# A change to a kernel

A Trainium2 kernel in Tile. Each change is traced through the code before it is run; then its result is given, and at the end why.

## The inputs

From the reference program:

~~~python
kernel_name = 'mk_macaron_d4_jaxref_r8_7e680e'
~~~

The reference program's inputs, by name, type and shape:

~~~text
L0_attn_x: float32 [4, 1024, 128]
L0_attn_Wq: float32 [128, 128]
L0_attn_Wk: float32 [128, 128]
L0_attn_Wv: float32 [128, 128]
L0_attn_Wfc: float32 [128, 128]
L0_ffn_router_w: float32 [8, 128]
L0_ffn_w1: float32 [8, 512, 128]
L0_ffn_b1: float32 [8, 512]
L0_ffn_w2: float32 [8, 128, 512]
L0_ffn_b2: float32 [8, 128]
L1_attn_w_qkv: float32 [128, 384]
L1_attn_w_out: float32 [128, 128]
L1_attn_b_out: float32 [128]
L1_ffn_w_gate: int32 [384, 128]
L1_ffn_w_up: int32 [384, 128]
L1_ffn_w_down: int32 [128, 384]
L2_attn_Wq: float32 [128, 128]
L2_attn_bq: float32 [128]
L2_attn_Wk: float32 [128, 128]
L2_attn_bk: float32 [128]
L2_attn_Wv: float32 [128, 128]
L2_attn_bv: float32 [128]
L2_attn_gamma: float32 []
L2_ffn_router_w: float32 [128, 8]
L2_ffn_router_b: float32 [8]
L2_ffn_w1: float32 [8, 128, 512]
L2_ffn_b1: float32 [8, 512]
L2_ffn_w2: float32 [8, 512, 128]
L2_ffn_b2: float32 [8, 128]
L3_attn_time_maa_x: float32 [128]
L3_attn_time_maa_w: float32 [128]
L3_attn_time_maa_k: float32 [128]
L3_attn_time_maa_v: float32 [128]
L3_attn_time_maa_r: float32 [128]
L3_attn_time_maa_g: float32 [128]
L3_attn_time_maa_w1: float32 [128, 160]
L3_attn_time_maa_w2: float32 [5, 32, 128]
L3_attn_time_decay: float32 [128]
L3_attn_time_decay_w1: float32 [128, 64]
L3_attn_time_decay_w2: float32 [64, 128]
L3_attn_time_faaaa: float32 [16, 8]
L3_attn_W_r: float32 [128, 128]
L3_attn_W_k: float32 [128, 128]
L3_attn_W_v: float32 [128, 128]
L3_attn_W_g: float32 [128, 128]
L3_attn_W_o: float32 [128, 128]
L3_attn_ln_gamma: float32 [128]
L3_attn_ln_beta: float32 [128]
L3_ffn_W_r: float32 [128, 128]
L3_ffn_W_k: float32 [128, 128]
L3_ffn_W_v: float32 [128, 128]
L3_ffn_mu_r: float32 [128]
L3_ffn_mu_k: float32 [128]
~~~

## The kernel

This version passes the check below. Parts that the changes do not touch are left out, as marked.

~~~python
import math
from contextlib import ExitStack
import numpy as np
import concourse.bass as bass
import concourse.tile as tile
from concourse import mybir
from concourse._compat import with_exitstack
F32 = mybir.dt.float32
I32 = mybir.dt.int32
AF = mybir.ActivationFunctionType
ALU = mybir.AluOpType
AX = mybir.AxisListType
P = 128
B, S, D = 4, 1024, 128
NH, HD = 16, 8
NE, FC = 8, 4
NT = S // P
HALF = 512
GROUP = 2
GT = GROUP * NT
SLOTS = P
BLOCKS = (GT * P * 2 + NE * (SLOTS - 1)) // SLOTS
MOE_W = 2 * FC * P + FC + D
HIDC = 3
LN_EPS = 1e-5
GN_EPS = 1e-5 * 64
L2_EPS = 1e-6
STAGES = ("l0", "l1_attn", "l2", "l3")
def _pack(items):
    cols = []
    for _, a in items:
        a = np.asarray(a)
        a = a.reshape(a.shape[0], -1)
        if a.shape[0] < P:
            a = np.concatenate([a, np.zeros((P - a.shape[0], a.shape[1]), a.dtype)], 0)
        cols.append(a)
    return np.ascontiguousarray(np.concatenate(cols, 1))
def _where(items):
    at, out = 0, {}
    for name, a in items:
        shape = np.shape(a)
        n = int(np.prod(shape[1:]))
        out[name] = (at, n, shape)
        at += n
    return out
# ... lines 46 to 50 left out
    c0 = [
        ("ident", np.eye(P, dtype=f)),
        ("mean", np.full((P, P), 1.0 / P, f)),
        ("rev", np.broadcast_to((8 - n8).astype(f), (P, 8))),
        ("below", (p[:, None] < p[None, :]).astype(f)),
        ("ones", np.ones((P, P), f)),
# ... lines 57 to 76 left out
    c3 = [
        ("sums", (h[:, None, None] == np.arange(32) - NH * turned).astype(f)),
        ("vrows", ((p % 32)[:, None, None] == NH * turned + h).astype(f)),
        ("bonus", (h[:, None] == p % NH).astype(f)),
        ("gcenter", np.eye(P, dtype=f) - (p[:, None] % NH == p % NH).astype(f) / HD),
        ("gmean", (p[:, None] % NH == n16).astype(f) / HD),
    ]
    return {"c0": c0, "c1": c1, "c2": c2, "c3": c3}
def _col(v):
    return np.asarray(v).reshape(-1, 1)
def _moe_pack(w1, w2, b1, b2):
    w2 = w2.reshape(FC, P, NE, D).transpose(1, 2, 0, 3).reshape(P, NE, FC * D)
    b1 = b1.reshape(NE, FC, P).transpose(2, 0, 1)
    return np.concatenate([w1, w2, b1, np.broadcast_to(b2, (P, NE, D))], 2)
def _packs(i):
    bc = np.broadcast_to
# ... lines 93 to 98 left out
    wv = i["L0_attn_Wv"].T.reshape(D, NH, HD).transpose(0, 2, 1).reshape(D, D)
# ... lines 100 to 143 left out
    at = np.arange(P)
# ... lines 145 to 167 left out
class Macaron:
    def __init__(self, ctx, tc, x, out, packs, where):
        self.tc, self.nc = tc, tc.nc
        self.x, self.out, self.packs, self.where = x, out, packs, where
        pool = lambda name, bufs, **k: ctx.enter_context(tc.tile_pool(name=name, bufs=bufs, **k))
        self.res = pool("res", 1)
        self.wpool = pool("weights", 1)
        self.n = 0
    def name(self, s):
        self.n += 1
        return f"{s}_{self.n}"
    def t(self, pool, shape, tag, dtype=F32, **k):
        return pool.tile(shape, dtype, tag=tag, name=self.name(tag), **k)
    def psum(self, name, bufs):
        return self.tc.tile_pool(name=self.name(name), bufs=bufs, space=bass.MemoryType.PSUM, reuse_waits="tile")
    def mm(self, out, lhsT, rhs, start=True, stop=True):
        self.nc.tensor.matmul(out, lhsT, rhs, start=start, stop=stop)
    def load(self, name, pool=None, tag=None, pieces=1):
        src = self.packs[name]
        n = src.shape[1]
        sb = self.t(pool or self.wpool, [P, n], tag or name, dtype=src.dtype)
# ... lines 189 to 193 left out
        for part, (at, size, shape) in self.where[name].items():
# ... lines 195 to 199 left out
    def add_half(self, b, c, o):
        X = self.X[b]
        self.nc.vector.scalar_tensor_tensor(X[:, c], o, 0.5, X[:, c], ALU.mult, ALU.add)
    def centered(self, w, n):
        p = self.t(self.side, [P, HALF], "bank")[:, 0:n]
        self.mm(p, self.c0["center"], w)
        out = self.t(self.res, [P, n], "cw", bufs=4)
        self.nc.scalar.copy(out, p)
        return out
    def scales(self, pool, wp, sq, tag):
        var = self.t(pool, [P, NT], "bank")
        for i in range(NT):
            self.mm(var[:, i : i + 1], sq[:, i * P : (i + 1) * P], self.c0["mean"][:, 0:1])
        std = self.t(wp, [P, NT], tag + "std")
        self.nc.scalar.activation(std, var, AF.Sqrt, bias=self.eps_ln)
        r = self.t(wp, [P, NT], tag + "rstd")
        self.nc.vector.reciprocal(r, std)
        return r
    def route(self, ps, wp, m, batches, out):
        nc, c0 = self.nc, self.c0
        v = nc.vector
        mark = "abcd"[batches[0]]
        one = lambda shape, tag, dtype=F32: self.t(wp, shape, tag + mark, dtype, bufs=1)
        bank = lambda shape: self.t(ps, list(shape), "bank")
        rows = self.tc.dram_tile([GT * P, D], F32, name=self.name("rows"))
        L = one([P, GT, NE], "g_l")
        for n, b in enumerate(batches):
            X = self.X[b]
# ... lines 228 to 252 left out
        wide = lambda a: a.to_broadcast(full)
        rev = wide(c0["rev"].unsqueeze(1))
        pick = one([P, 2, GT, NE], "g_pick")
        at = one(full, "g_at")
        def top(L, n):
            top = small(f"g_m{n}")
            v.tensor_reduce(top, L, AX.X, ALU.max)
            v.tensor_tensor(at, L, wide(top), ALU.is_equal)
            v.tensor_tensor(at, at, rev, ALU.mult)
            first = small(f"g_f{n}")
            v.tensor_reduce(first, at, AX.X, ALU.max)
            v.tensor_tensor(pick[:, n], at, wide(first), ALU.is_equal)
            return top
# ... lines 266 to 276 left out
        tiles = counts[:, 1, :]
        upto = one([P, NE, GT], "g_upto")
        v.tensor_tensor_scan(upto.rearrange("p e i -> p (e i)"), c0["ones"], tiles, 0.0, ALU.mult, ALU.add)
        of = one([P, NE, 1], "g_of")
        v.tensor_reduce(of, tiles.rearrange("p (e i) -> p e i", i=GT), AX.X, ALU.add)
        sq = [P, NE, GT]
# ... lines 283 to 286 left out
        ends = one([P, NE, 1], "g_ends")
# ... lines 288 to 295 left out
        mine = one(all_, "g_mine")
        v.tensor_tensor(mine, pick, upto.rearrange("p e i -> p i e").unsqueeze(1).to_broadcast(all_), ALU.mult)
        slot = one([P, 2 * GT, 1], "g_slot", I32)
# ... lines 299 to 303 left out
        lane, col = one([P, 2 * GT, 1], "g_lane"), one([P, 2 * GT, 1], "g_col")
# ... lines 305 to 308 left out
        past = one(sh, "g_past")
# ... lines 310 to 322 left out
        held = bank((P, BLOCKS))
# ... lines 324 to 327 left out
            v.tensor_tensor(lanes, c0["lane"].unsqueeze(1).to_broadcast(sh), lane[:, c].to_broadcast(sh), ALU.is_equal)
# ... lines 329 to 348 left out
        out.update(rows=rows, source=source, target=target, expert=expert, p1=p1, p2=p2)
        yield 2
    def experts(self, ps, wp, weights, func, plan):
        nc = self.nc
        SP = mybir.EngineType.SP
        rows, source, target, expert = (plan[k] for k in ("rows", "source", "target", "expert"))
        res = plan["res"] = self.tc.dram_tile([2 * GT * P + BLOCKS * P, D], F32, name=self.name("res"))
        group = self.name("scatter")
        at = lambda ap: bass.IndirectOffsetOnAxis(ap=ap, axis=0)
        bank = lambda shape: self.t(ps, list(shape), "bank")
        def down(k, w, h):
            o = bank((P, D))
            for fc in range(FC):
                self.mm(o, h[:, fc, :], w[:, (FC + fc) * P : (FC + fc + 1) * P], start=fc == 0, stop=fc == FC - 1)
            y = self.t(wp, [P, D], "e_y", bufs=6)
            nc.vector.tensor_tensor(y, o, w[:, MOE_W - D :], ALU.add)
            ins = nc.gpsimd.indirect_dma_start(
                out=res[:, :], out_offset=at(target[:, k : k + 1]), in_=y, in_offset=None
            )
            self.tc.declare_no_dep(ins.ins, group=group, reason="the slots of a group have rows of their own")
            self.tc.add_to_no_dep_group(group, ins.ins)
# ... lines 370 to 382 left out
            nc.tensor.transpose(tp, xg, self.c0["ident"])
# ... lines 384 to 395 left out
        yield 1
    def combine(self, ps, wp, batches, plan):
        nc = self.nc
        for n, b in enumerate(batches):
# ... lines 400 to 412 left out
                    nc.tensor.transpose(tp[:, j, :], y[1][:, i, :], self.c0["ident"])
                self.add_half(b, slice(h * HALF, (h + 1) * HALF), tp.rearrange("p i t -> p (i t)"))
            yield 6
    def l0_attn(self, ps, wp, m, b):
        nc = self.nc
        v = nc.vector
        X = self.X[b]
        scale = 1.0 / math.sqrt(HD)
        bank = lambda shape=(P, HALF): self.t(ps, list(shape), "bank")
        sq = self.t(wp, [P, S], "sq", bufs=1)
# ... lines 423 to 429 left out
        def projected(i):
            pq = bank((P, 3 * D))
            self.mm(pq, X[:, i * P : (i + 1) * P], m["wqkvc"])
            qkv = self.t(wp, [P, 3, D], "qkv", bufs=3)
            nc.scalar.mul(qkv.rearrange("p a b -> p (a b)"), pq, r[:, i : i + 1])
            return qkv
# ... lines 436 to 449 left out
        def summed(qkv, ex):
            sm = self.t(wp, [P, NH, 1], "sm")
            v.tensor_reduce(sm, ex, AX.X, ALU.add)
            v.reciprocal(sm, sm)
            values = qkv[:, 2, :].rearrange("p (d t) -> p d t", d=HD)
            sh = [P, NH, HD, NH]
            pv = self.t(wp, sh, "prod", bufs=3)
            v.tensor_tensor(pv, ex.unsqueeze(2).to_broadcast(sh), values.unsqueeze(1).to_broadcast(sh), ALU.mult)
            o = self.t(wp, [P, NH, HD], "o")
            v.tensor_reduce(o, pv, AX.X, ALU.add)
            v.tensor_tensor(o, o, sm.to_broadcast([P, NH, HD]), ALU.mult)
            return o.rearrange("p h d -> p (h d)")
# ... lines 462 to 474 left out
            nc.tensor.transpose(oT, o, self.c0["ident"])
# ... lines 476 to 482 left out
    def l1_weights(self):
        nc = self.nc
        with self.tc.tile_pool(name="l1int", bufs=1) as ip:
            raw = self.load("l1f", ip)
            out = {}
            for k, r in raw.items():
                out[k] = self.t(self.wpool, [P, HIDC, P], f"l1f_{k}")
                flat = r if len(r.shape) == 2 else r.rearrange("p a b -> p (a b)")
                nc.vector.tensor_scalar(
                    out[k].rearrange("p a b -> p (a b)"), flat, float(np.float32(1.0 / 127.0)), None, ALU.mult
                )
        return out
    def l1_ffn(self, ps, wp, m, b):
        nc, c0 = self.nc, self.c0
        X = self.X[b]
        bank = lambda shape=(P, HALF): self.t(ps, list(shape), "bank")
        halves = [slice(h * HALF, (h + 1) * HALF) for h in range(2)]
        sq, xc = self.t(wp, [P, S], "sq", bufs=1), self.t(wp, [P, S], "xc", bufs=1)
# ... lines 501 to 529 left out
    def l1_attn(self, m, c1):
        nc = self.nc
        scale = HD ** -0.5
        LEAD, RING = 11, 4
        v = nc.vector
        PE = mybir.EngineType.PE
        with ExitStack() as ctx:
            enter = ctx.enter_context
            wp = enter(self.tc.tile_pool(name="l1a", bufs=2))
# ... lines 539 to 554 left out
            ons, dense = {}, {}
            def project(w, x):
                o = two()
                for h in range(2):
                    self.mm(o[:, h * HALF : (h + 1) * HALF], w, x[:, h * HALF : (h + 1) * HALF])
                return o
            def prepare(b):
                c, X = self.c0, self.X[b]
                cen = project(c["center"], X)
# ... lines 564 to 599 left out
            def spread(n):
                b, g4 = n // 4, n % 4
                for tag, to in (("qd", qz), ("kd", kz)):
                    for g in range(4):
                        at, of = 32 * g + 1, (4 * g4 + g) * HD
                        nc.sync.dma_start(out=to[n % RING][at : at + HD, :], in_=dense[b, tag][of : of + HD, :])
                nc.gpsimd.tensor_copy(
                    va[n % RING][:, :, :, 1 : 1 + HD],
                    dense[b, "vd"][:, :, 32 * g4 : 32 * g4 + 32].rearrange("p t (h d) -> p t h d", d=HD),
                )
            def greatest(unit, pair, nm):
                n, (c, it, h) = unit // 16, (unit // 8, unit % 8 // 2, unit % 2)
                at = (c % 2 * 4 + it) * P
                s = two((P, 2, HALF))
                for j in range(2):
                    rows = slice(64 * pair + 32 * j, 64 * pair + 32 * j + 32)
                    self.mm(s[:, j, :], qz[n % RING][rows, at : at + P], kz[n % RING][rows, h * HALF : (h + 1) * HALF])
                v.tensor_reduce(nm[:, it, h, 2 * pair : 2 * pair + 2], s, AX.X, ALU.max, negate=True)
            def shifted(chunk, nm, qm):
                top = tops[chunk % 2]
                v.tensor_tensor(top[:, :, :, 0], nm[:, :, 0, :], nm[:, :, 1, :], ALU.min)
                yield
                tp = two((P, HALF))
                for i in range(4):
                    nc.tensor.transpose(
                        tp[:, i * P : (i + 1) * P], top[:, i].rearrange("p g r -> p (g r)"), self.c0["ident"]
                    )
                at = chunk % 2 * HALF
                v.tensor_tensor(qm, qz[chunk // 2 % RING][:, at : at + HALF], tp, ALU.add)
                yield
            def scores(unit, pair, qm, es):
                n, jt = unit // 16, unit % 8
                for j in range(2):
                    g = 2 * pair + j
                    rows = slice(32 * g, 32 * g + 32)
                    s = self.t(p2, [P, HALF], "s")
                    self.mm(s, kz[n % RING][rows, jt * P : (jt + 1) * P], qm[rows, :])
                    es[g] = self.t(wp, [P, HALF], "e", bufs=10)
                    nc.scalar.activation(es[g], s, AF.Exp, scale=scale)
            def values(unit, o, es, half):
                n, jt = unit // 16, unit % 8
                c = slice(half * HALF // 2, (half + 1) * HALF // 2)
                for g in range(4):
                    self.mm(
                        o[32 * g : 32 * g + 32, c], va[n % RING][:, jt, g, :], es[g][:, c],
                        start=jt == 0 and half == 0, stop=jt == NT - 1 and half == 1,
                    )
            def normalized(chunk, o):
# ... lines 648 to 667 left out
                if g4 == 3:
# ... lines 669 to 681 left out
                    X = self.X[b]
# ... lines 683 to 720 left out
    def l2_decay(self, ps, wp, m, c2):
        nc = self.nc
        v = nc.vector
        one = lambda shape, tag: self.t(wp, shape, tag, bufs=1)
        gp = one([P, 8], "gp")
# ... lines 726 to 728 left out
        G = one([P, P], "G")
# ... lines 730 to 739 left out
    def l2_attn(self, ps, wp, m, decay, b):
        nc, c0 = self.nc, self.c0
        v = nc.vector
        X = self.X[b]
        gp, G, grow = decay
        bank = lambda shape=(P, HALF): self.t(ps, list(shape), "bank")
        halves = [slice(h * HALF, (h + 1) * HALF) for h in range(2)]
        sq, xc = self.t(wp, [P, S], "sq", bufs=1), self.t(wp, [P, S], "xc", bufs=1)
# ... lines 748 to 754 left out
        xn, q, k = (self.t(wp, [P, S], tag, bufs=1) for tag in ("xn", "q", "k"))
# ... lines 756 to 773 left out
        for i in range(NT):
            c = slice(i * P, (i + 1) * P)
            kvp = bank((P, 2 * D))
            self.mm(kvp, xn[:, c], m["wkv"])
            kv = self.t(wp, [P, 3 * D], "kv", bufs=3)
            v.tensor_tensor(kv[:, 0 : 2 * D], m["bkv"], kvp, ALU.add)
            nc.vector.memset(kv[:, 2 * D :], 1.0)
            ks = self.t(wp, [P, D], "ks", bufs=3)
            v.tensor_scalar(ks, kv[:, 0:D], 0.0, G[:, P - 1 : P], ALU.max, ALU.mult)
            ap = bank((P, P))
            self.mm(ap, k[:, c], q[:, i, :])
# ... lines 785 to 787 left out
            for j in range(2):
                self.mm(nd[:, j, :], kv[:, (1 + j) * D : (2 + j) * D], at, stop=state is None)
                if state is not None:
                    self.mm(nd[:, j, :], state[:, j * D : (j + 1) * D], qs[:, i, :], start=False)
            if i < NT - 1:
                sp = bank((P, 2 * D))
                self.mm(sp, ks, kv[:, D:])
                new = self.t(wp, [P, 2 * D], "state", bufs=3)
                if state is None:
                    v.tensor_copy(new, sp)
                else:
                    v.scalar_tensor_tensor(new, state, gp[:, 7:8], sp, ALU.mult, ALU.add)
                state = new
            den = self.t(wp, [P, P], "den", bufs=3)
            v.tensor_scalar(den, nd[:, 1, :], L2_EPS, None, ALU.add)
            v.reciprocal(den, den)
            y = self.t(wp, [P, P], "y")
            v.tensor_tensor(y, den, nd[:, 0, :], ALU.mult)
            v.tensor_tensor(X[:, c], X[:, c], y, ALU.add)
            yield 5
    def normed(self, ps, wp, b, h, before):
        nc, c0 = self.nc, self.c0
        x = self.X[b][:, h * HALF : (h + 1) * HALF]
        cen = self.t(ps, [P, HALF], "bank")
        self.mm(cen, c0["center"], x)
        sq, xc = self.t(wp, [P, HALF], "n_sq", bufs=1), self.t(wp, [P, HALF], "n_xc", bufs=1)
        nc.scalar.activation(sq, cen, AF.Square)
        nc.scalar.copy(xc, cen)
        var = self.t(ps, [P, 4], "bank")
        for i in range(4):
            self.mm(var[:, i : i + 1], sq[:, i * P : (i + 1) * P], c0["mean"][:, 0:1])
        std, r = self.t(wp, [P, 4], "n_std"), self.t(wp, [P, 4], "n_r")
        nc.scalar.activation(std, var, AF.Sqrt, bias=self.eps_ln)
        nc.vector.reciprocal(r, std)
        bc = self.t(ps, [P, 4, P], "bank")
        for i in range(4):
            self.mm(bc[:, i, :], r[:, i : i + 1].to_broadcast([P, P]), c0["ident"])
        xn = self.t(wp, [P, HALF + 1], "xn")
        if before is None:
            nc.gpsimd.memset(xn[:, 0:1], 0.0)
        else:
            nc.gpsimd.tensor_copy(xn[:, 0:1], before[:, HALF:])
        nc.vector.tensor_tensor(xn[:, 1:], xc, bc.rearrange("p i t -> p (i t)"), ALU.mult)
        return xn
    def l3_ffn_weights(self, m):
        v, t = self.nc.vector, lambda n, tag: self.t(self.res, [P, n], tag)
        out = {}
        for k in "rk":
            rest = t(1, f"rest_{k}")
            v.tensor_scalar(rest, m["mu" + k], -1.0, 1.0, ALU.mult, ALU.add)
            for part, by in (("now", m["mu" + k]), ("past", rest)):
                out[part + k] = t(P, f"{part}_{k}")
                v.tensor_scalar(out[part + k], m["w" + k], by, None, ALU.mult)
        out["wv"] = t(P, "half_wv")
        v.tensor_scalar(out["wv"], m["wv"], 0.5, None, ALU.mult)
        return out
    def l3_ffn(self, ps, wp, m, b):
        nc = self.nc
        bank = lambda: self.t(ps, [P, HALF], "bank")
        xn = None
        for h in range(2):
            X = self.X[b][:, h * HALF : (h + 1) * HALF]
            xn = self.normed(ps, wp, b, h, xn)
            yield 3
            x, xp = xn[:, 1:], xn[:, 0:HALF]
            def mixed(k):
                o = bank()
                self.mm(o, m["now" + k], x, stop=False)
                self.mm(o, m["past" + k], xp, start=False)
                return o
            r, k, y = (self.t(wp, [P, HALF], tag, bufs=1) for tag in ("r", "k", "y"))
            k2 = self.t(wp, [P, HALF], "kv")
            nc.scalar.activation(k, mixed("k"), AF.Relu)
            nc.scalar.activation(k2, k, AF.Square)
            nc.scalar.activation(r, mixed("r"), AF.Sigmoid)
            yield 4
            o = bank()
            self.mm(o, m["wv"], k2)
            nc.vector.tensor_tensor(y, r, o, ALU.mult)
            nc.gpsimd.tensor_tensor(X, X, y, ALU.add)
            yield 2
    def l3_time_weights(self, m):
        v, t = self.nc.vector, lambda tag: self.t(self.res, [P, P], tag)
        out = dict(m)
        for k in ("lng", "lnb"):
            out["o" + k] = t("wo_" + k)
            v.tensor_scalar(out["o" + k], m["wo"], m[k], None, ALU.mult)
        return out
    def l3_time(self, ps, wave, wp, m, c3, b):
        nc = self.nc
        v, act, pool = nc.vector, nc.scalar.activation, nc.gpsimd
        bank = lambda shape=(P, HALF): self.t(ps, list(shape), "bank")
        four = lambda: [self.t(wave, [P, HALF], "wave") for _ in range(4)]
        one = lambda tag, rows=P, bufs=1: self.t(wp, [rows, HALF], tag, bufs=bufs)
        xn = carry = None
        for h in range(2):
            X = self.X[b][:, h * HALF : (h + 1) * HALF]
            xn = self.normed(ps, wp, b, h, xn)
            yield 3
            x, xp = xn[:, 1:], xn[:, 0:HALF]
            xx, xxx = one("xx"), one("xxx")
            pool.tensor_tensor(xx, xp, x, ALU.subtract)
            v.scalar_tensor_tensor(xxx, xx, m["maa"][:, 0:1], x, ALU.mult, ALU.add)
            lo, hi = one("lo"), one("hi", 32)
            lp = bank()
            self.mm(lp, m["w1"][:, 0:P], xxx)
            act(lo, lp, AF.Tanh)
            hp = bank((32, HALF))
            self.mm(hp, m["w1"][:, P : P + 32], xxx)
            act(hi, hp, AF.Tanh)
            yield 4
            mp = four()
            for f in range(4):
                rows = slice(32 * f, 32 * f + 32)
                self.mm(mp[f], m["w2"][rows, :], lo[rows, :])
            def mixed(f, mp):
                t = one("mix", bufs=3)
                v.scalar_tensor_tensor(t, mp, m["maa"][:, f + 1 : f + 2], xx, ALU.add, ALU.mult)
                pool.tensor_tensor(t, t, x, ALU.add)
                return t
            def project(w, x_in, rows=P):
                o = bank((rows, HALF))
                self.mm(o, w, x_in)
                return o
            dt, wdec, k, r, g, vals = one("dt", 64), one("wdec"), one("k"), one("r"), one("g"), one("vals")
            act(dt, project(m["dw1"], mixed(0, mp[0]), 64), AF.Tanh)
            nc.scalar.copy(k, project(m["wk"], mixed(1, mp[1])))
            yield 3
            act(wdec, project(m["dw2"], dt), AF.Exp, bias=m["td"])
            act(wdec, wdec, AF.Exp, scale=-1.0)
            nc.scalar.copy(vals, project(m["wv"], mixed(2, mp[2])))
            nc.scalar.copy(r, project(m["wr"], mixed(3, mp[3])))
            yield 3
            gp = bank()
            self.mm(gp, m["w2l"], hi)
            act(g, project(m["wg"], mixed(4, gp)), AF.Silu)
            ruk, y = one("ruk"), one("y")
            v.scalar_tensor_tensor(ruk, r, m["u"], k, ALU.mult, ALU.mult)
            v.tensor_tensor(y, vals, project(c3["bonus"], ruk), ALU.mult)
            yield 3
            acc = bank()
            last, carry = carry, self.t(wp, [P, HD], "carry")
            for w in range(2):
                vb = four()
                for q in range(4):
                    rows = slice(32 * q, 32 * q + 32)
                    self.mm(vb[q], c3["vrows"][rows, w, :], vals[rows, :])
                zs = []
                for q in range(4):
                    j = 4 * w + q
                    kv = one("kv", bufs=2)
                    v.tensor_tensor(kv, k, vb[q], ALU.mult)
                    st = self.t(wp, [P, HALF + 1], "st", bufs=3)
                    if last is None:
                        pool.memset(st[:, 0:1], 0.0)
                    else:
                        pool.tensor_copy(st[:, 0:1], last[:, j : j + 1])
                    v.tensor_tensor_scan(
                        st[:, 1:], wdec, kv, 0.0 if last is None else last[:, j : j + 1], ALU.mult, ALU.add
                    )
                    if h == 0:
                        pool.tensor_copy(carry[:, j : j + 1], st[:, HALF:])
                    z = one("z", bufs=6)
                    pool.tensor_tensor(z, st[:, 0:HALF], r, ALU.mult)
                    zs.append(z)
                    yield 2
                for q in range(4):
                    self.mm(acc[32 * q : 32 * q + 32, :], c3["sums"][:, w, :], zs[q], start=w == 0, stop=w == 1)
            v.tensor_tensor(y, y, acc, ALU.add)
            cen = project(c3["gcenter"], y)
            yc, sq = one("yc"), one("sq")
            act(sq, cen, AF.Square)
            nc.scalar.copy(yc, cen)
            var = bank((P, 4, NH))
            for i in range(4):
                self.mm(var[:, i, :], sq[:, i * P : (i + 1) * P], c3["gmean"])
            std, rs = self.t(wp, [P, 4, NH], "gstd"), self.t(wp, [P, 4, NH], "grs")
            act(std, var, AF.Sqrt, bias=self.eps_gn)
            v.reciprocal(rs, std)
            wide = self.t(wp, [P, 4, HD, NH], "gwide", bufs=1)
            nc.scalar.copy(wide, rs.unsqueeze(2).to_broadcast([P, 4, HD, NH]))
            yield 3
            bc = bank((P, 4, P))
            for i in range(4):
                self.mm(bc[:, i, :], wide[:, i].rearrange("p j h -> p (j h)"), self.c0["ident"])
            v.tensor_tensor(yc, yc, bc.rearrange("p i t -> p (i t)"), ALU.mult)
            pool.tensor_tensor(yc, yc, g, ALU.mult)
            o = bank()
            self.mm(o, m["olnb"], g, stop=False)
            self.mm(o, m["olng"], yc, start=False)
            v.tensor_tensor(X, X, o, ALU.add)
            yield 3
    def lanes(self, *lanes):
        lanes = [list(lane) for lane in lanes]
        clock, active, done = [0.0] * len(lanes), [None] * len(lanes), set()
        while any(lanes) or any(active):
            ready = []
            for n, lane in enumerate(lanes):
                if active[n] is None and lane and done.issuperset(lane[0][1]):
                    name, _, start = lane.pop(0)
                    active[n] = (name, start())
                    clock[n] = max(clock[n], min([clock[o] for o in range(len(lanes)) if o != n and active[o]] or [0]))
                if active[n]:
                    ready.append((clock[n], n))
            _, n = min(ready)
            cost = next(active[n][1], None)
            if cost is None:
                done.add(active[n][0])
                active[n] = None
            else:
                clock[n] += cost
    def macaron(self, name, moe, func, first, middle, last):
        weights, (side, main), wp = self.packs[name + "m"], (self.side, self.main), self.fp
        halves = [range(g, g + GROUP) for g in range(0, B, GROUP)]
        A, Z = halves
        plans = {}
        def task(kind, ps, n, half):
            plan = plans.setdefault((n, half), {})
            start = {
                "route": lambda: self.route(ps, wp, moe, half, plan),
                "experts": lambda: self.experts(ps, wp, weights, func, plan),
                "combine": lambda: self.combine(ps, wp, half, plan),
            }[kind]
            return lambda: (yield from start())
        key = lambda kind, n, half: f"{kind}{n}{half[0]}"
        t = lambda kind, ps, n, half, *after: (key(kind, n, half), after, task(kind, ps, n, half))
        by = lambda what, half: [f"{what}{b}" for b in half]
        front = [[(f"first{b}", (), lambda b=b: first(b)) for b in half] if first else [] for half in halves]
        before = [by("first", half) if first else [] for half in halves]
# ... lines 1017 to 1032 left out
    def run(self, stages):
        nc = self.nc
        self.X = []
        self.c0 = self.load("c0")
        for b in range(B):
            X = self.t(self.res, [P, S], f"x{b}")
# ... lines 1039 to 1042 left out
        self.eps_gn = self.t(self.res, [P, 1], "eps_gn")
# ... lines 1044 to 1050 left out
        def weights(name):
            if name not in have:
                have[name] = self.l1_weights() if name == "l1f" else self.load(name, tag=tags.get(name))
            return have[name]
        sb = lambda name, bufs=2, **k: self.tc.tile_pool(name=name, bufs=bufs, reuse_waits="tile", **k)
        for n, name in enumerate(stages):
# ... lines 1057 to 1059 left out
            if name in ("l0", "l2"):
                with self.psum("main", 4) as self.main, self.psum("side", 4) as self.side, sb(name + "moe") as self.fp:
                    moe = dict(weights(name + "s"))
                    moe["rwc"] = self.centered(moe["rw"], NE)
                    with ExitStack() as right:
                        enter = lambda name, bufs=2: right.enter_context(sb(name, bufs, side="right"))
                        l1f = lambda p: lambda b: self.l1_ffn(self.side, p, weights("l1f"), b)
                        m = dict(weights(name + "a"))
                        if name == "l0":
                            m["wqkvc"] = self.centered(m["wqkv"], 3 * D)
                            pa, pf = enter("l0a"), enter("l1f0")
                            attn = lambda b: self.l0_attn(self.side, pa, m, b)
                            self.macaron("l0", moe, AF.Gelu, None, attn, l1f(pf))
                        else:
                            pa, pf = enter("l2a"), enter("l1f1")
                            decay = self.l2_decay(self.side, pa, m, weights("c2"))
                            attn = lambda b: self.l2_attn(self.side, pa, m, decay, b)
                            self.macaron("l2", moe, AF.Relu, l1f(pf), attn, None)
            elif name == "l1_attn":
                with sb("ln1") as self.lnp:
                    self.l1_attn(weights("l1a"), weights("c1"))
            else:
                f, t, c3 = self.l3_ffn_weights(weights("l3f")), self.l3_time_weights(weights("l3a")), weights("c3")
                with ExitStack() as ctx:
                    wave = ctx.enter_context(self.psum("wave", 4))
                    def lane(name, side, batches):
                        ps, wp = ctx.enter_context(self.psum(name, 2)), ctx.enter_context(sb(name, side=side))
                        for b in batches:
                            yield f"ffn{b}0", (), lambda b=b: self.l3_ffn(ps, wp, f, b)
                            yield f"time{b}", (), lambda b=b: self.l3_time(ps, wave, wp, t, c3, b)
                            yield f"ffn{b}1", (), lambda b=b: self.l3_ffn(ps, wp, f, b)
                    self.lanes(lane("even", "left", range(0, B, 2)), lane("odd", "right", range(1, B, 2)))
        for b in range(B):
            nc.sync.dma_start(out=self.out[:, b * S : (b + 1) * S], in_=self.X[b])
@with_exitstack
def macaron_kernel(ctx: ExitStack, tc: tile.TileContext, x, out, packs, where, stages=STAGES):
    Macaron(ctx, tc, x, out, packs, where).run(stages)
def _build(inputs, stages=STAGES):
    import concourse.bacc as _bacc
    inputs = {k: np.asarray(v) for k, v in inputs.items()}
    nc = _bacc.Bacc("TRN2", target_bir_lowering=False, num_devices=1)
    arrays, packs, where = {}, {}, {}
    def given(name, a):
        arrays[name] = a
        return nc.dram_tensor(name, a.shape, mybir.dt.from_np(a.dtype), kind="ExternalInput").ap()
    x = given("in_x_dram", np.ascontiguousarray(inputs["L0_attn_x"].reshape(B * S, D).T))
    for name, items in _packs(inputs).items():
        packs[name] = given(f"in_{name}_dram", _pack(items))
        where[name] = _where(items)
    out = nc.dram_tensor("out_0_dram", (D, B * S), F32, kind="ExternalOutput").ap()
    with tile.TileContext(nc) as tc:
        macaron_kernel(tc, x, out, packs, where, stages)
    return nc, arrays
def kernel(**inputs):
    from concourse.bass_utils import run_bass_kernel_spmd as _run
    nc, arrays = _build(inputs)
    r = _run(nc, [arrays], core_ids=[0])
    got = r.results[0]["out_0_dram"]
    return np.ascontiguousarray(got.T).reshape(B, S, D)
~~~

## The check

Each version is built for the chip and then run in the instruction-level simulator with its race detector on. The run must end, and the outputs must be finite and agree with the reference within bounds. A version can fail by a data race, a semaphore race, a deadlock, NaN or inf, wrong values, a read of memory that it has not written, or a refusal by the build. The simulator fills memory that was never written with NaN and refuses most reads of bytes that still belong to an earlier tile. Tile gives a tile its slot at its first write; tiles of one tag take their slots in the order in which the code first writes them, while other ready work may be reordered; a deadlock over slots is found when the kernel is built.

## Change 1, to the kernel above

~~~diff
--- before.py
+++ after.py
@@ -805,67 +805,64 @@
             v.tensor_tensor(y, den, nd[:, 0, :], ALU.mult)
             v.tensor_tensor(X[:, c], X[:, c], y, ALU.add)
             yield 5
-    def normed(self, ps, wp, b, h, before):
+    def normed(self, ps, tmp, wp, b, h, before):
         nc, c0 = self.nc, self.c0
         x = self.X[b][:, h * HALF : (h + 1) * HALF]
         cen = self.t(ps, [P, HALF], "bank")
         self.mm(cen, c0["center"], x)
-        sq, xc = self.t(wp, [P, HALF], "n_sq", bufs=1), self.t(wp, [P, HALF], "n_xc", bufs=1)
+        sq, xc = self.t(tmp, [P, HALF], "n_sq"), self.t(tmp, [P, HALF], "n_xc")
         nc.scalar.activation(sq, cen, AF.Square)
         nc.scalar.copy(xc, cen)
         var = self.t(ps, [P, 4], "bank")
         for i in range(4):
             self.mm(var[:, i : i + 1], sq[:, i * P : (i + 1) * P], c0["mean"][:, 0:1])
-        std, r = self.t(wp, [P, 4], "n_std"), self.t(wp, [P, 4], "n_r")
+        std, r = self.t(tmp, [P, 4], "n_std"), self.t(tmp, [P, 4], "n_r")
         nc.scalar.activation(std, var, AF.Sqrt, bias=self.eps_ln)
         nc.vector.reciprocal(r, std)
         bc = self.t(ps, [P, 4, P], "bank")
         for i in range(4):
             self.mm(bc[:, i, :], r[:, i : i + 1].to_broadcast([P, P]), c0["ident"])
-        xn = self.t(wp, [P, HALF + 1], "xn")
+        xn = self.t(wp, [P, HALF + 1], "xn", bufs=3)
         if before is None:
-            nc.gpsimd.memset(xn[:, 0:1], 0.0)
+            nc.vector.memset(xn[:, 0:1], 0.0)
         else:
-            nc.gpsimd.tensor_copy(xn[:, 0:1], before[:, HALF:])
+            nc.scalar.copy(xn[:, 0:1], before[:, HALF:])
         nc.vector.tensor_tensor(xn[:, 1:], xc, bc.rearrange("p i t -> p (i t)"), ALU.mult)
         return xn
     def l3_ffn_weights(self, m):
         v, t = self.nc.vector, lambda n, tag: self.t(self.res, [P, n], tag)
-        out = {}
+        out = dict(m)
         for k in "rk":
-            rest = t(1, f"rest_{k}")
-            v.tensor_scalar(rest, m["mu" + k], -1.0, 1.0, ALU.mult, ALU.add)
-            for part, by in (("now", m["mu" + k]), ("past", rest)):
-                out[part + k] = t(P, f"{part}_{k}")
-                v.tensor_scalar(out[part + k], m["w" + k], by, None, ALU.mult)
+            out["rest" + k] = t(1, f"rest_{k}")
+            v.tensor_scalar(out["rest" + k], m["mu" + k], -1.0, 1.0, ALU.mult, ALU.add)
         out["wv"] = t(P, "half_wv")
         v.tensor_scalar(out["wv"], m["wv"], 0.5, None, ALU.mult)
         return out
-    def l3_ffn(self, ps, wp, m, b):
+    def l3_ffn(self, ps, tmp, wp, m, b, h, seen):
         nc = self.nc
         bank = lambda: self.t(ps, [P, HALF], "bank")
-        xn = None
-        for h in range(2):
-            X = self.X[b][:, h * HALF : (h + 1) * HALF]
-            xn = self.normed(ps, wp, b, h, xn)
-            yield 3
-            x, xp = xn[:, 1:], xn[:, 0:HALF]
-            def mixed(k):
-                o = bank()
-                self.mm(o, m["now" + k], x, stop=False)
-                self.mm(o, m["past" + k], xp, start=False)
-                return o
-            r, k, y = (self.t(wp, [P, HALF], tag, bufs=1) for tag in ("r", "k", "y"))
-            k2 = self.t(wp, [P, HALF], "kv")
-            nc.scalar.activation(k, mixed("k"), AF.Relu)
-            nc.scalar.activation(k2, k, AF.Square)
-            nc.scalar.activation(r, mixed("r"), AF.Sigmoid)
-            yield 4
+        one = lambda tag: self.t(wp, [P, HALF], tag, bufs=1)
+        X = self.X[b][:, h * HALF : (h + 1) * HALF]
+        xn = seen[h] = self.normed(ps, tmp, wp, b, h, seen[h - 1] if h else None)
+        yield 5
+        x, xp = xn[:, 1:], xn[:, 0:HALF]
+        def mixed(k):
+            t = self.t(wp, [P, HALF], "mix")
+            nc.scalar.mul(t, xp, m["rest" + k])
+            nc.vector.scalar_tensor_tensor(t, x, m["mu" + k], t, ALU.mult, ALU.add)
             o = bank()
-            self.mm(o, m["wv"], k2)
-            nc.vector.tensor_tensor(y, r, o, ALU.mult)
-            nc.gpsimd.tensor_tensor(X, X, y, ALU.add)
-            yield 2
+            self.mm(o, m["w" + k], t)
+            return o
+        k, k2, r, y = one("t1"), one("t2"), one("t3"), one("t4")
+        nc.scalar.activation(k, mixed("k"), AF.Relu)
+        nc.scalar.activation(k2, k, AF.Square)
+        nc.scalar.activation(r, mixed("r"), AF.Sigmoid)
+        yield 4
+        o = bank()
+        self.mm(o, m["wv"], k2)
+        nc.vector.tensor_tensor(y, r, o, ALU.mult)
+        nc.gpsimd.tensor_tensor(X, X, y, ALU.add)
+        yield 3
     def l3_time_weights(self, m):
         v, t = self.nc.vector, lambda tag: self.t(self.res, [P, P], tag)
         out = dict(m)
@@ -873,110 +870,170 @@
             out["o" + k] = t("wo_" + k)
             v.tensor_scalar(out["o" + k], m["wo"], m[k], None, ALU.mult)
         return out
-    def l3_time(self, ps, wave, wp, m, c3, b):
+    def together(self, matmuls):
+        first = None
+        for out, lhsT, rhs, start, stop in reversed(matmuls):
+            i = self.nc.tensor.matmul(out, lhsT, rhs, start=start, stop=stop)
+            if first is None:
+                first = i.ins
+            else:
+                self.tc.add_manual_dep(
+                    i.ins, first.name, mybir.DependencyInfo(mybir.DependencyClass.NoSync, mybir.DependencyReason.DATA),
+                    reason="side by side",
+                )
+    def l3_prepare(self, ps, tmp, wp, m, c3, b, h, seen, out):
         nc = self.nc
         v, act, pool = nc.vector, nc.scalar.activation, nc.gpsimd
         bank = lambda shape=(P, HALF): self.t(ps, list(shape), "bank")
-        four = lambda: [self.t(wave, [P, HALF], "wave") for _ in range(4)]
         one = lambda tag, rows=P, bufs=1: self.t(wp, [rows, HALF], tag, bufs=bufs)
-        xn = carry = None
-        for h in range(2):
-            X = self.X[b][:, h * HALF : (h + 1) * HALF]
-            xn = self.normed(ps, wp, b, h, xn)
-            yield 3
-            x, xp = xn[:, 1:], xn[:, 0:HALF]
-            xx, xxx = one("xx"), one("xxx")
-            pool.tensor_tensor(xx, xp, x, ALU.subtract)
-            v.scalar_tensor_tensor(xxx, xx, m["maa"][:, 0:1], x, ALU.mult, ALU.add)
-            lo, hi = one("lo"), one("hi", 32)
-            lp = bank()
-            self.mm(lp, m["w1"][:, 0:P], xxx)
-            act(lo, lp, AF.Tanh)
-            hp = bank((32, HALF))
-            self.mm(hp, m["w1"][:, P : P + 32], xxx)
-            act(hi, hp, AF.Tanh)
-            yield 4
-            mp = four()
-            for f in range(4):
-                rows = slice(32 * f, 32 * f + 32)
-                self.mm(mp[f], m["w2"][rows, :], lo[rows, :])
-            def mixed(f, mp):
-                t = one("mix", bufs=3)
-                v.scalar_tensor_tensor(t, mp, m["maa"][:, f + 1 : f + 2], xx, ALU.add, ALU.mult)
+        xn = seen[h] = self.normed(ps, tmp, wp, b, h, seen[h - 1] if h else None)
+        yield 5
+        x, xp = xn[:, 1:], xn[:, 0:HALF]
+        xx, xxx = one("xx"), one("t1")
+        pool.tensor_tensor(xx, xp, x, ALU.subtract)
+        v.scalar_tensor_tensor(xxx, xx, m["maa"][:, 0:1], x, ALU.mult, ALU.add)
+        lo, hi = one("t2"), one("t3", 32)
+        lp = bank()
+        self.mm(lp, m["w1"][:, 0:P], xxx)
+        act(lo, lp, AF.Tanh)
+        hp = bank((32, HALF))
+        self.mm(hp, m["w1"][:, P : P + 32], xxx)
+        act(hi, hp, AF.Tanh)
+        yield 5
+        def mixed(fs):
+            mp = [bank() for _ in fs]
+            rows = [slice(32 * f, 32 * f + 32) for f in fs]
+            if fs == (4,):
+                self.mm(mp[0], m["w2l"], hi)
+            else:
+                self.together([(mp[i], m["w2"][rows[i], :], lo[rows[i], :], True, True) for i in range(2)])
+            ts = []
+            for i, f in enumerate(fs):
+                t = one("mix", bufs=2)
+                v.scalar_tensor_tensor(t, mp[i], m["maa"][:, f + 1 : f + 2], xx, ALU.add, ALU.mult)
                 pool.tensor_tensor(t, t, x, ALU.add)
-                return t
-            def project(w, x_in, rows=P):
-                o = bank((rows, HALF))
-                self.mm(o, w, x_in)
-                return o
-            dt, wdec, k, r, g, vals = one("dt", 64), one("wdec"), one("k"), one("r"), one("g"), one("vals")
-            act(dt, project(m["dw1"], mixed(0, mp[0]), 64), AF.Tanh)
-            nc.scalar.copy(k, project(m["wk"], mixed(1, mp[1])))
-            yield 3
-            act(wdec, project(m["dw2"], dt), AF.Exp, bias=m["td"])
-            act(wdec, wdec, AF.Exp, scale=-1.0)
-            nc.scalar.copy(vals, project(m["wv"], mixed(2, mp[2])))
-            nc.scalar.copy(r, project(m["wr"], mixed(3, mp[3])))
-            yield 3
-            gp = bank()
-            self.mm(gp, m["w2l"], hi)
-            act(g, project(m["wg"], mixed(4, gp)), AF.Silu)
-            ruk, y = one("ruk"), one("y")
-            v.scalar_tensor_tensor(ruk, r, m["u"], k, ALU.mult, ALU.mult)
-            v.tensor_tensor(y, vals, project(c3["bonus"], ruk), ALU.mult)
-            yield 3
-            acc = bank()
-            last, carry = carry, self.t(wp, [P, HD], "carry")
-            for w in range(2):
-                vb = four()
-                for q in range(4):
-                    rows = slice(32 * q, 32 * q + 32)
-                    self.mm(vb[q], c3["vrows"][rows, w, :], vals[rows, :])
-                zs = []
-                for q in range(4):
-                    j = 4 * w + q
-                    kv = one("kv", bufs=2)
-                    v.tensor_tensor(kv, k, vb[q], ALU.mult)
+                ts.append(t)
+            return ts
+        def project(w, x_in, rows=P):
+            o = bank((rows, HALF))
+            self.mm(o, w, x_in)
+            return o
+        dt = one("t4", 64)
+        wdec, k, vals, r = (one(tag) for tag in ("wdec", "k", "vals", "r"))
+        g, y = one("g", bufs=2), one("y", bufs=2)
+        td, tk = mixed((0, 1))
+        act(dt, project(m["dw1"], td, 64), AF.Tanh)
+        nc.scalar.copy(k, project(m["wk"], tk))
+        yield 5
+        act(wdec, project(m["dw2"], dt), AF.Exp, bias=m["td"])
+        act(wdec, wdec, AF.Exp, scale=-1.0)
+        tv, tr = mixed((2, 3))
+        nc.scalar.copy(vals, project(m["wv"], tv))
+        nc.scalar.copy(r, project(m["wr"], tr))
+        yield 5
+        (tg,) = mixed((4,))
+        act(g, project(m["wg"], tg), AF.Silu)
+        ruk = one("t1")
+        v.scalar_tensor_tensor(ruk, r, m["u"], k, ALU.mult, ALU.mult)
+        v.tensor_tensor(y, vals, project(c3["bonus"], ruk), ALU.mult)
+        out.update(wdec=wdec, k=k, vals=vals, r=r, g=g, y=y)
+        yield 4
+    def l3_recur(self, wave, ps, wp, c3, b, h, carries, given):
+        nc = self.nc
+        v, pool = nc.vector, nc.gpsimd
+        wdec, k, vals, r, y = (given[x] for x in ("wdec", "k", "vals", "r", "y"))
+        acc = self.t(ps, [P, HALF], "acc")
+        carry = carries[b] if h else self.t(wp, [P, HD], f"carry{b % 2}")
+        carries[b] = carry
+        for w in range(2):
+            zs = []
+            for pair in range(2):
+                js = [4 * w + 2 * pair + i for i in range(2)]
+                vb = [self.t(wave, [P, HALF], "wave") for _ in js]
+                rows = [slice(32 * (j % 4), 32 * (j % 4) + 32) for j in js]
+                self.together([(vb[i], c3["vrows"][rows[i], w, :], vals[rows[i], :], True, True) for i in range(2)])
+                kv = []
+                for i in range(2):
+                    kv.append(self.t(wp, [P, HALF], "kv", bufs=3))
+                    v.tensor_tensor(kv[i], k, vb[i], ALU.mult)
+                for i, j in enumerate(js):
                     st = self.t(wp, [P, HALF + 1], "st", bufs=3)
-                    if last is None:
-                        pool.memset(st[:, 0:1], 0.0)
+                    if h == 0:
+                        v.memset(st[:, 0:1], 0.0)
                     else:
-                        pool.tensor_copy(st[:, 0:1], last[:, j : j + 1])
+                        nc.scalar.copy(st[:, 0:1], carry[:, j : j + 1])
                     v.tensor_tensor_scan(
-                        st[:, 1:], wdec, kv, 0.0 if last is None else last[:, j : j + 1], ALU.mult, ALU.add
+                        st[:, 1:], wdec, kv[i], carry[:, j : j + 1] if h else 0.0, ALU.mult, ALU.add
                     )
                     if h == 0:
-                        pool.tensor_copy(carry[:, j : j + 1], st[:, HALF:])
-                    z = one("z", bufs=6)
+                        nc.scalar.copy(carry[:, j : j + 1], st[:, HALF:])
+                    z = self.t(wp, [P, HALF], "z", bufs=6)
                     pool.tensor_tensor(z, st[:, 0:HALF], r, ALU.mult)
                     zs.append(z)
-                    yield 2
-                for q in range(4):
-                    self.mm(acc[32 * q : 32 * q + 32, :], c3["sums"][:, w, :], zs[q], start=w == 0, stop=w == 1)
-            v.tensor_tensor(y, y, acc, ALU.add)
-            cen = project(c3["gcenter"], y)
-            yc, sq = one("yc"), one("sq")
-            act(sq, cen, AF.Square)
-            nc.scalar.copy(yc, cen)
-            var = bank((P, 4, NH))
-            for i in range(4):
-                self.mm(var[:, i, :], sq[:, i * P : (i + 1) * P], c3["gmean"])
-            std, rs = self.t(wp, [P, 4, NH], "gstd"), self.t(wp, [P, 4, NH], "grs")
-            act(std, var, AF.Sqrt, bias=self.eps_gn)
-            v.reciprocal(rs, std)
-            wide = self.t(wp, [P, 4, HD, NH], "gwide", bufs=1)
-            nc.scalar.copy(wide, rs.unsqueeze(2).to_broadcast([P, 4, HD, NH]))
-            yield 3
-            bc = bank((P, 4, P))
-            for i in range(4):
-                self.mm(bc[:, i, :], wide[:, i].rearrange("p j h -> p (j h)"), self.c0["ident"])
-            v.tensor_tensor(yc, yc, bc.rearrange("p i t -> p (i t)"), ALU.mult)
-            pool.tensor_tensor(yc, yc, g, ALU.mult)
-            o = bank()
-            self.mm(o, m["olnb"], g, stop=False)
-            self.mm(o, m["olng"], yc, start=False)
-            v.tensor_tensor(X, X, o, ALU.add)
-            yield 3
+                yield 4.5
+            self.together(
+                [(acc[32 * q : 32 * q + 32, :], c3["sums"][:, w, :], zs[q], w == 0, w == 1) for q in range(4)]
+            )
+        v.tensor_tensor(y, y, acc, ALU.add)
+        yield 1
+    def l3_finish(self, ps, wp, m, c3, b, h, given):
+        nc = self.nc
+        v, act, pool = nc.vector, nc.scalar.activation, nc.gpsimd
+        g, y = given["g"], given["y"]
+        bank = lambda shape=(P, HALF): self.t(ps, list(shape), "bank")
+        X = self.X[b][:, h * HALF : (h + 1) * HALF]
+        cen = bank()
+        self.mm(cen, c3["gcenter"], y)
+        sq, yc = self.t(wp, [P, HALF], "t1", bufs=1), self.t(wp, [P, HALF], "t2", bufs=1)
+        act(sq, cen, AF.Square)
+        nc.scalar.copy(yc, cen)
+        var = bank((P, 4, NH))
+        for i in range(4):
+            self.mm(var[:, i, :], sq[:, i * P : (i + 1) * P], c3["gmean"])
+        std, rs = self.t(wp, [P, 4, NH], "gstd"), self.t(wp, [P, 4, NH], "grs")
+        act(std, var, AF.Sqrt, bias=self.eps_gn)
+        v.reciprocal(rs, std)
+        wide = self.t(wp, [P, 4, HD, NH], "t3", bufs=1)
+        nc.scalar.copy(wide, rs.unsqueeze(2).to_broadcast([P, 4, HD, NH]))
+        yield 5
+        bc = bank((P, 4, P))
+        for i in range(4):
+            self.mm(bc[:, i, :], wide[:, i].rearrange("p j h -> p (j h)"), self.c0["ident"])
+        v.tensor_tensor(yc, yc, bc.rearrange("p i t -> p (i t)"), ALU.mult)
+        pool.tensor_tensor(yc, yc, g, ALU.mult)
+        o = bank()
+        self.mm(o, m["olnb"], g, stop=False)
+        self.mm(o, m["olng"], yc, start=False)
+        v.tensor_tensor(X, X, o, ALU.add)
+        yield 6
+    def layer3(self, f, t, c3):
+        sb = lambda name, bufs=2, **k: self.tc.tile_pool(name=name, bufs=bufs, reuse_waits="tile", **k)
+        with ExitStack() as ctx:
+            enter = ctx.enter_context
+            wave, accs, tail, prep = (
+                enter(self.psum(name, n)) for name, n in (("l3wave", 2), ("l3acc", 1), ("l3tail", 2), ("l3prep", 3))
+            )
+            tmp, even, rec = enter(sb("l3tmp")), enter(sb("l3even")), enter(sb("l3rec"))
+            odd, end = enter(sb("l3odd", side="right")), enter(sb("l3end", side="right"))
+            given, carries, seen = {}, {}, {}
+            start = lambda f, *a: lambda: f(*a)
+            units = [(b + i, h) for b in range(0, B, 2) for h in range(2) for i in range(2)]
+            fronts, recs, ends = ([], []), [], []
+            for b, h in units:
+                u = f"{b}{h}"
+                mine = given[b, h] = {}
+                wp = (even, odd)[b % 2]
+                s = [seen.setdefault((b, i), {}) for i in range(3)]
+                fronts[b % 2].extend([
+                    (f"ffn{u}0", (), start(self.l3_ffn, prep, tmp, wp, f, b, h, s[0])),
+                    (f"prepare{u}", (), start(self.l3_prepare, prep, tmp, wp, t, c3, b, h, s[1], mine)),
+                ])
+                recs.append((f"recur{u}", (f"prepare{u}",), start(self.l3_recur, wave, accs, rec, c3, b, h, carries, mine)))
+                ends.extend([
+                    (f"finish{u}", (f"recur{u}",), start(self.l3_finish, tail, end, t, c3, b, h, mine)),
+                    (f"ffn{u}1", (), start(self.l3_ffn, tail, tmp, end, f, b, h, s[2])),
+                ])
+            self.lanes(*fronts, recs, ends)
     def lanes(self, *lanes):
         lanes = [list(lane) for lane in lanes]
         clock, active, done = [0.0] * len(lanes), [None] * len(lanes), set()
@@ -1080,15 +1137,7 @@
                     self.l1_attn(weights("l1a"), weights("c1"))
             else:
                 f, t, c3 = self.l3_ffn_weights(weights("l3f")), self.l3_time_weights(weights("l3a")), weights("c3")
-                with ExitStack() as ctx:
-                    wave = ctx.enter_context(self.psum("wave", 4))
-                    def lane(name, side, batches):
-                        ps, wp = ctx.enter_context(self.psum(name, 2)), ctx.enter_context(sb(name, side=side))
-                        for b in batches:
-                            yield f"ffn{b}0", (), lambda b=b: self.l3_ffn(ps, wp, f, b)
-                            yield f"time{b}", (), lambda b=b: self.l3_time(ps, wave, wp, t, c3, b)
-                            yield f"ffn{b}1", (), lambda b=b: self.l3_ffn(ps, wp, f, b)
-                    self.lanes(lane("even", "left", range(0, B, 2)), lane("odd", "right", range(1, B, 2)))
+                self.layer3(f, t, c3)
         for b in range(B):
             nc.sync.dma_start(out=self.out[:, b * S : (b + 1) * S], in_=self.X[b])
 @with_exitstack
~~~

### Trace

1. The diff, hunk by hunk.
   - `normed`: scratch tags `n_sq`, `n_xc`, `n_std`, `n_r` move to a shared pool `tmp` (bufs 2). `xn` gets `bufs=3`. Column 0 is written by VectorE memset or a ScalarE copy.
   - `l3_ffn_weights`: the `now`/`past` products are gone; `restr` and `restk` join `dict(m)`.
   - `l3_ffn`: one half per call; mixes into `mix`, then one matmul; tags `t1..t4`; `seen` carries `xn`.
   - `together`: issues matmuls in reverse with NoSync edges.
   - `l3_time` is split into `l3_prepare`, `l3_recur` and `l3_finish`.
   - `layer3`: PSUM pools 2+1+2+3, five SBUF pools, four lanes. `run` calls it.

2. PSUM total. `l3wave` 2, `l3acc` 1, `l3tail` 2, `l3prep` 3 sum to 8 banks. Every bank tile is at most 512 fp32 wide, so each fits one bank. The Trainium skill's PSUM page gives 8 banks per partition; the fit is exact.

3. SBUF. Each front pool holds xn 3, mix 2, t1–t4, xx, wdec, k, vals, r, g 2 and y 2: 18 tiles of about 2 KiB. Two fronts are about 72 KiB, `rec` about 24, `end` about 19, `tmp` about 8, or 123 KiB in all. The old lanes held about 33 such tiles each, about 132 KiB for two. `res` also loses four 512-byte weights. Space shrinks.

4. FFN algebra. Before: (w·mu)ᵀx + (w·rest)ᵀxp. After: `nc.scalar.mul(t, xp, m["rest" + k])`, then `x*mu + t`, then `m["w" + k]`. mu and rest are [P,1] scalars on the contraction axis, so the sums agree. `m["wr"]`, `m["wk"]`, `m["mur"]`, `m["muk"]` are keys that the old code already read; `rest` is written in the weights function. All operands start at partition 0, so no quadrant mismatch arises.

5. `xn` ring on the even front: ffn000→A, prepare00→B, ffn010→C (reads A column 512), prepare01→D. D takes A's slot and reads B. A's last reader is in ffn010, traced before D. B is still resident. On `end` the order is 00, 10, 01, 11: a, b, c (reads a), d (a's slot, reads b). Three slots suffice in both.

6. Is the token-shift column the right one? Each of the three normed streams has its own dictionary, `s[0]`, `s[1]`, `s[2]`, keyed by (b, i), and `seen[h - 1]` is the previous half of the same stream. It was written when that half was traced, earlier in the same lane. The values match the old `before`.

7. `together` for `mixed((0, 1))`: mp[1] is written first, then mp[0]. They are separate tiles, hence separate banks, with rows 32..63 and 0..31. The skill's warning on different row tiles in one bank does not apply. The edge runs from the later-traced matmul to the earlier one on the same engine, so it agrees with trace order and makes no cycle.

8. `together` for `acc`: four outputs at partitions 96, 64, 32, 0 of one bank, K=128. Each has `start` at w==0. The skill's PSUM page makes the zero region bank × written quadrants, so q=3's clear leaves q=0..2 alone. At w==1 each quadrant adds to its own bits, and different column tiles may share a bank. The reverse order changes nothing.

9. Recurrence, h=0, j=0: st column 0 is zero, the scan fills 1..512, `carry[:, 0:1]` takes `st[:, HALF:]`, and z uses `st[:, 0:HALF]`. Middle, j=3: pair 1, rows 96..127, w=0. Last, j=7: rows 96..127, w=1. At h=1 column 0 and the scan seed read `carry[:, j : j + 1]`, all eight columns written at h=0. Batch 2 gets a second `carry0` slot. kv needs 2 of 3, z 4 of 6, st 1 at a time of 3.

10. Reused tags in `l3_prepare`: t1 is xxx then ruk, t2 is lo, t3 is hi, t4 is dt. lo's last reader is `mixed((2, 3))` and hi's is `mixed((4,))`; the next writers of t2 and t3 come in a later task of the same lane. `mix` has two slots and two live tiles.

11. Suspicion: `wdec`, `k`, `vals`, `r` have one slot, and nothing in `lanes` holds prepare01 behind recur00. Costs: a front unit is 12+24=36, a recur is 8·4.5+1=37, finish plus ffn is 23. So prepare01 is traced at about 48–72 while recur00 runs 36–73; prepare20 writes k near 94, recur01 is traced 110–147; prepare21 writes k near 130, recur20 near 184–221. The new tile's writer waits for a release that depends on every accessor of the old tile, later-traced ones included. Data are safe; the remaining question is a cycle.

12. Cycle through `prep`: k20, k30 and wdec20 may hold all three banks until recur01 and recur11. Those need prepare01 and prepare11, traced by 72, plus `rec`, `wave` and `acc`, which no front uses. In rec order recur10 comes between, and prepare10 ended at 36. The later wait of k21 on recur20 needs prepare20, finished at 108. No prep bank is needed by what is waited for.

13. Cycle through `g`/`y` (two slots) and `tmp` (shared with the end lane). y20 waits for finish00, which uses only `tail` and `end`. y30 waits for finish10, behind ffn001, whose `n_sq` stands behind the normed calls of ffn200, ffn300, prepare20 and prepare30. Those precede k20 in the bank order and need at most recur00 and recur10. y21 waits for finish01, behind ffn101, whose `n_sq` follows the normed calls near 108–120; they need k20, k30, y20 and y30 settled, that is recur01, recur11, finish00 and finish10, none of which is after ffn101. y31 waits for finish11, behind ffn011, and no front normed call remains unsettled there. No cycle closes.

14. `tail` has two banks: cen, var, bc, o are each read before the second-next is written. `normed` has no yield inside, so its two-slot scratch does not interleave. `given` is read only when a generator's body starts, after its prerequisite is in `done`. Arguments in each `start(...)` match the new signatures; the `f` of the lambda `start` shadows `layer3`'s `f` only inside that lambda.

15. Engines: GpSimd touches only SBUF here (xx, t, z, yc, X with y); PSUM reads of mp, vb, acc and bc are on VectorE and the rest on ScalarE. Dependencies on X halves stay ordered ffn0, prepare, finish, ffn1.

16. Bodies of `run` and `load` are partly left out and add nothing the verdict rests on. The riskiest new access is prepare's rewrite of the single-slot `k`/`wdec` ahead of an untraced recur; the `(f"prepare{u}",)` gating and the recs' separate pools `rec`, `wave`, `accs` close it. No fault stands; the forecast is a pass, with slot deadlock the residual risk.

Verdict before the run: it passes the check (chance of passing: 86 in 100).

### Result

The version passed the check. It also gave the right result on a Trainium2 chip.

## Why change 1 passed

A near version deadlocked:

~~~text
DeadlockException: Deadlock detected!
Tile xn_7111_25070 (needed by I-25071, InstTensorCopy from kernel.py::829) is waiting for a slot of tag 'xn' of pool 'l3even' (bufs=2); all of that tag's slots are held by xn_7004_24813, xn_7038_24901.
Tile xn_7134_25128 (needed by I-25129, InstTensorCopy from kernel.py::829) is waiting for a slot of tag 'xn' of pool 'l3odd' (bufs=2); all of that tag's slots are held by xn_7012_24836, xn_7052_24936.
Tile st_7363_25703 (needed by I-25704, InstTensorCopy from kernel.py::964) is waiting for a slot of tag 'st' of pool 'l3rec' (bufs=3); all of that tag's slots are held by st_7343_25655, st_7345_25660, st_7361_25698.
[cut]
~~~

From that version to this one:

~~~diff
--- before.py
+++ after.py
@@ -823,5 +823,5 @@
         for i in range(4):
             self.mm(bc[:, i, :], r[:, i : i + 1].to_broadcast([P, P]), c0["ident"])
-        xn = self.t(wp, [P, HALF + 1], "xn")
+        xn = self.t(wp, [P, HALF + 1], "xn", bufs=3)
         if before is None:
             nc.vector.memset(xn[:, 0:1], 0.0)
~~~

The place most easily broken is the ring of `xn`. After the change a lane interleaves streams: `l3even` first-writes `xn` in the order ffn000, prepare00, ffn010, prepare01. The third tile starts with `nc.scalar.copy(xn[:, 0:1], before[:, HALF:])`, and its `before` is the first tile, while the fourth, first-written after it, still has to read the second, so first, second and third must exist together. `bufs=3` gives that. The fourth takes the first tile's slot and reads the second, so its slot can be freed.

With the pool's two slots the third tile needs the slot of the very tile its first write reads, or that of the second, which the fourth tile's first write still has to read. The first tile's release waits for that copy, the second's release waits for the fourth tile's copy in prepare01, which comes behind the third tile's first write, and that first write waits for one of the two releases: a cycle. The message fits: `xn_7111_25070`, needed by a TensorCopy, waits while `xn_7004_24813` and `xn_7038_24901` hold both slots of `l3even`; `l3odd` shows the same. The `st` line is likely downstream, since the message is cut. The rule that a release depends on all accessors comes from the documented behaviour of Tile; the cycle comes from the code and the message.

In `end`, `xn` also needs three slots (00, 10, 01 reads 00). The earlier kernel ran both halves of one stage consecutively, so two slots were enough there.

The trace in hindsight. The forecast was right. Step 5 decided it: it ran the ring A, B, C, D and found that C reads A and that three slots suffice, though it did not say that two slots would deadlock, and step 16 named the rewrite of `k`/`wdec` as riskiest instead.

Step 11 is false in its arithmetic: `yield 4.5` stands in the `pair` loop, outside `for i, j in enumerate(js)`, so a recur yields it four times and costs 4·4.5+1=19, not 37. The times given for the recurs, and the positions of the finish and ffn tasks in step 13 that follow from them, are therefore wrong. Step 15 is false too. It says "the rest on ScalarE", but `v.tensor_tensor(X, X, o, ALU.add)`, `nc.vector.tensor_tensor(y, r, o, ALU.mult)` and the multiply by `project(c3["bonus"], ruk)` also read PSUM on VectorE; this is harmless, as VectorE may read PSUM.

Step 13 rested on those times: with a recur of 19, the trace of ffn001 starts before ffn200 and prepare20 and not behind their normed calls. The successful build settles its doubts and those of steps 11 and 12 about slot cycles.

To carry over. When a change interleaves several streams through one pool tag and a new tile's first write reads an older tile of that tag, count the tiles of that tag first-written up to and including the new one that are still to be read, those first-written before the one read included, and give the tag at least that many slots.
